# A change to a kernel

A Trainium2 kernel in Tile. Each change is traced through the code before it is run; then its result is given, and at the end why.

## The inputs

The reference program's inputs, by name, type and shape:

~~~text
x: float32 [64, 128, 128]
ctx_1024: float32 [64, 77, 128]
L0_xattn_norm1_w: float32 [128]
L0_xattn_norm1_b: float32 [128]
L0_xattn_norm2_w: float32 [128]
L0_xattn_norm2_b: float32 [128]
L0_xattn_norm3_w: float32 [128]
L0_xattn_norm3_b: float32 [128]
L0_xattn_gamma1: float32 [128]
L0_xattn_gamma2: float32 [128]
L0_xattn_fc1_w: float32 [4, 128]
L0_xattn_fc1_b: float32 [4]
L0_xattn_fc2_w: float32 [128, 4]
L0_xattn_fc2_b: float32 [128]
L1_xattn_gamma: float32 [128]
L1_xattn_beta: float32 [128]
L2_xattn_sa_ln_g: float32 [128]
L2_xattn_sa_ln_b: float32 [128]
L2_xattn_sa_in_w: float32 [384, 128]
L2_xattn_sa_in_b: float32 [384]
L2_xattn_sa_out_w: float32 [128, 128]
L2_xattn_sa_out_b: float32 [128]
L2_xattn_ca_q_ln_g: float32 [128]
L2_xattn_ca_q_ln_b: float32 [128]
L2_xattn_ca_kv_ln_g: float32 [128]
L2_xattn_ca_kv_ln_b: float32 [128]
L2_xattn_ca_in_w: float32 [384, 128]
L2_xattn_ca_in_b: float32 [384]
L2_xattn_ca_out_w: float32 [128, 128]
L2_xattn_ca_out_b: float32 [128]
L2_xattn_moe_ln_g: float32 [128]
L2_xattn_moe_ln_b: float32 [128]
L2_xattn_router_w: float32 [8, 128]
L2_xattn_router_b: float32 [8]
L2_xattn_e_fc1_w: float32 [8, 512, 128]
L2_xattn_e_fc1_b: float32 [8, 512]
L2_xattn_e_fc2_w: float32 [8, 128, 512]
L2_xattn_e_fc2_b: float32 [8, 128]
L3_xattn_Wq_s: float32 [16, 128, 8]
L3_xattn_bq_s: float32 [16, 8]
L3_xattn_Wk_s: float32 [16, 128, 8]
L3_xattn_bk_s: float32 [16, 8]
L3_xattn_Wv_s: float32 [16, 128, 8]
L3_xattn_bv_s: float32 [16, 8]
L3_xattn_Wo_s: float32 [128, 128]
L3_xattn_bo_s: float32 [128]
L3_xattn_Wq_c: float32 [16, 128, 8]
L3_xattn_bq_c: float32 [16, 8]
L3_xattn_Wk_c: float32 [16, 128, 8]
L3_xattn_bk_c: float32 [16, 8]
L3_xattn_Wv_c: float32 [16, 128, 8]
L3_xattn_bv_c: float32 [16, 8]
L3_xattn_Wo_c: float32 [128, 128]
L3_xattn_bo_c: float32 [128]
L3_xattn_W1: float32 [128, 512]
L3_xattn_b1: float32 [512]
L3_xattn_W2: float32 [512, 128]
L3_xattn_b2: float32 [128]
L3_xattn_g1: float32 [128]
L3_xattn_be1: float32 [128]
L3_xattn_g2: float32 [128]
L3_xattn_be2: float32 [128]
L3_xattn_g3: float32 [128]
L3_xattn_be3: float32 [128]
~~~

## The kernel

This version passes the check below.

~~~python
from contextlib import ExitStack
import concourse.bass as bass
import concourse.tile as tile
from concourse import mybir
from concourse._compat import with_exitstack
from concourse.masks import make_causal_mask, make_identity
F32 = mybir.dt.float32
BF16 = mybir.dt.bfloat16
AF = mybir.ActivationFunctionType
ALU = mybir.AluOpType
AX = mybir.AxisListType
PSUM = bass.MemoryType.PSUM
P = 128
NH = 16
DH = 8
NJ = 4
B = 64
SK = 77
NB = 4
NE = 8
NC = 4
SG = 2
NCOL = SG * NB
NT = (2 * P * NCOL + NE * (P - 1)) // P
NL = 3
EPS = 1e-5
MASKED = -1e30
MATS = [
    "2s_q", "2s_k", "2s_v", "2s_o", "2c_q", "2c_k", "2c_v", "2c_o",
    "3s_q", "3s_k", "3s_v", "3s_o", "3c_q", "3c_k", "3c_v", "3c_o",
]
COLS = [
    "n1_w", "n1_b", "n2_w", "n2_b", "sa_g", "sa_b", "caq_g", "caq_b", "cakv_g", "cakv_b",
    "moe_g", "moe_b", "2s_bq", "2s_bk", "2c_bq", "2c_bk", "3s_bq", "3s_bk", "3c_bq", "3c_bk", "fc1_b",
    "n3_w", "n3_b",
]
ROWS = [
    "n2_w", "n2_b", "n3_w", "n3_b", "gamma1", "gamma2", "fc2_b", "l1_g", "l1_b",
    "2s_bv", "2s_bo", "2c_bv", "2c_bo", "3s_bv", "3s_bo", "3c_bv", "3c_bo",
    "ff_b2", "g1", "be1", "g2", "be2", "g3", "be3",
]
def bc(ap, axis, n):
    ap = ap.unsqueeze(axis)
    shape = list(ap.shape)
    shape[axis] = n
    return ap.to_broadcast(shape)
def interleave(*gens):
    gens = [g for g in gens if g is not None]
    while gens:
        for g in list(gens):
            if next(g, "end") == "end":
                gens.remove(g)
@with_exitstack
def tile_xattn_chain(
    ctx: ExitStack,
    tc: tile.TileContext,
    x: bass.AP,
    context: bass.AP,
    mats: bass.AP,
    cols: bass.AP,
    rows: bass.AP,
    fc1: bass.AP,
    fc2: bass.AP,
    router: bass.AP,
    router_b: bass.AP,
    moe_w1: bass.AP,
    moe_b1: bass.AP,
    moe_w2: bass.AP,
    moe_b2: bass.AP,
    ff_w1: bass.AP,
    ff_b1: bass.AP,
    ff_w2: bass.AP,
    out: bass.AP,
):
    nc = tc.nc
    V, S, G, T = nc.vector, nc.scalar, nc.gpsimd, nc.tensor
    const = ctx.enter_context(tc.tile_pool(name="const", bufs=1))
    io = ctx.enter_context(tc.tile_pool(name="io", bufs=2))
    keep = ctx.enter_context(tc.tile_pool(name="keep", bufs=2))
    work = ctx.enter_context(tc.tile_pool(name="work", bufs=2))
    attn = ctx.enter_context(tc.tile_pool(name="attn", bufs=3))
    small = ctx.enter_context(tc.tile_pool(name="small", bufs=4))
    sets = ctx.enter_context(tc.tile_pool(name="sets", bufs=2))
    dram = ctx.enter_context(tc.tile_pool(name="dram", bufs=1, space=bass.MemoryType.DRAM))
    ps1 = ctx.enter_context(tc.tile_pool(name="ps1", bufs=3, space=PSUM))
    pso = ctx.enter_context(tc.tile_pool(name="pso", bufs=1, space=PSUM))
    ps4 = ctx.enter_context(tc.tile_pool(name="ps4", bufs=1, space=PSUM))
    def bank():
        return ps1.tile([P, 512], F32, tag="bank", name="bank")
    def banks():
        return ps4.tile([P, 4, 512], F32, tag="banks", name="banks")
    def load(t):
        X = io.tile([P, NB, P], F32, tag="X", name="X")
        nc.sync.dma_start(out=X, in_=x[t * NB : (t + 1) * NB].rearrange("b q d -> q b d"))
        C = io.tile([SK, NB, P + 1], F32, tag="C", name="C")
        nc.sync.dma_start(out=C[:, :, 0:P], in_=context[t * NB : (t + 1) * NB].rearrange("b q d -> q b d"))
        V.memset(C[:, :, P : P + 1], 1.0)
        return {"t": t, "X": X, "C": C}
    states = [load(0)]
    col_sb = const.tile([P, len(COLS)], F32, name="col_sb")
    nc.scalar.dma_start(out=col_sb, in_=cols)
    row_sb = const.tile([P, len(ROWS), P], F32, name="row_sb")
    nc.scalar.dma_start(out=row_sb, in_=rows.rearrange("r d -> (r d)").partition_broadcast(P))
    fc1_sb = const.tile([P, 4], F32, name="fc1_sb")
    nc.scalar.dma_start(out=fc1_sb, in_=fc1)
    fc2_sb = const.tile([4, P], F32, name="fc2_sb")
    nc.scalar.dma_start(out=fc2_sb, in_=fc2)
    mat_sb = const.tile([P, len(MATS), P], F32, name="mat_sb")
    nc.scalar.dma_start(out=mat_sb, in_=mats.rearrange("m p d -> p m d"))
    router_sb = const.tile([P, NE], F32, name="router_sb")
    nc.scalar.dma_start(out=router_sb, in_=router)
    router_b_sb = const.tile([P, NE], F32, name="router_b_sb")
    nc.scalar.dma_start(out=router_b_sb, in_=router_b.partition_broadcast(P))
    moe_b1_sb = const.tile([P, NE, NC], F32, name="moe_b1_sb")
    nc.scalar.dma_start(out=moe_b1_sb.rearrange("p e c -> p (e c)"), in_=moe_b1)
    moe_b2_sb = const.tile([NE, P], F32, name="moe_b2_sb")
    nc.scalar.dma_start(out=moe_b2_sb, in_=moe_b2)
    ff_b1_sb = const.tile([P, NC], F32, name="ff_b1_sb")
    nc.scalar.dma_start(out=ff_b1_sb, in_=ff_b1)
    ff_w1_sb = const.tile([P, 512], F32, name="ff_w1_sb")
    nc.scalar.dma_start(out=ff_w1_sb, in_=ff_w1)
    ff_w2_sb = const.tile([P, NC, P], F32, name="ff_w2_sb")
    nc.scalar.dma_start(out=ff_w2_sb, in_=ff_w2)
    col = {n: col_sb[:, i : i + 1] for i, n in enumerate(COLS)}
    row = {n: row_sb[:, i, :] for i, n in enumerate(ROWS)}
    mat = {n: mat_sb[:, i, :] for i, n in enumerate(MATS)}
    ident = const.tile([P, P], F32, name="ident")
    make_identity(nc, ident)
    ident16 = const.tile([P, P], BF16, name="ident16")
    V.tensor_copy(ident16, ident)
    byf = const.tile([P, 4], F32, name="byf")
    byf_ps = bank()
    for k, n_ in enumerate(("g1", "be1", "g2", "be2")):
        T.transpose(byf_ps[:, k * P : (k + 1) * P], row[n_], ident)
        V.tensor_copy(byf[:, k : k + 1], byf_ps[:, k * P : k * P + 1])
        col[n_] = byf[:, k : k + 1]
    for n_, m_ in (("be1", "3c_bo"), ("be2", "ff_b2")):
        V.tensor_tensor(row[n_], row[n_], row[m_], ALU.add)
    hmask = const.tile([P, NJ], F32, name="hmask")
    V.tensor_reduce(hmask, ident.rearrange("p (g j d) -> p j g d", j=NJ, d=DH), AX.XY, ALU.add)
    kbias = {}
    for n in ("2s", "2c", "3s", "3c"):
        kb = const.tile([P, NJ], F32, name=f"kb_{n}")
        V.tensor_scalar(kb, hmask, col[f"{n}_bk"], None, ALU.mult)
        kbias[n] = kb
    causal = const.tile([P, P], F32, name="causal")
    make_causal_mask(nc, causal, MASKED)
    causal16 = const.tile([P, NJ, P], BF16, name="causal16")
    V.tensor_copy(causal16, bc(causal, 1, NJ))
    jmask = const.tile([P, NJ], F32, name="jmask")
    V.tensor_reduce(jmask, ident.rearrange("p (r j) -> p j r", j=NJ), AX.X, ALU.add)
    mhalf = const.tile([P, NB], F32, name="mhalf")
    V.memset(mhalf, -0.5)
    below = const.tile([P, NE, NE], F32, name="below")
    V.memset(below, 0.0)
    for e in range(1, NE):
        V.memset(below[:, e, 0:e], 1.0)
    upto = const.tile([P, NE, NE], F32, name="upto")
    V.memset(upto, 0.0)
    for e in range(NE):
        V.memset(upto[:, e, 0 : e + 1], 1.0)
    ones = const.tile([P, P], F32, name="ones")
    V.memset(ones, 1.0)
    ones16 = const.tile([P, P], BF16, name="ones16")
    V.tensor_copy(ones16, ones)
    earlier = const.tile([P, P], BF16, name="earlier")
    V.tensor_scalar(earlier, causal, 0.0, None, ALU.is_lt)
    iota_i = const.tile([P, NT + 2], mybir.dt.int32, name="iota_i")
    G.iota(iota_i[:, 0:NT], [[1, NT]], base=0, channel_multiplier=0)
    G.iota(iota_i[:, NT : NT + 1], [[1, 1]], base=0, channel_multiplier=1)
    iota_f = const.tile([P, NT + 2], F32, name="iota_f")
    V.tensor_copy(iota_f[:, 0 : NT + 1], iota_i[:, 0 : NT + 1])
    tile_no, part_no, quarter_no = iota_f[:, 0:NT], iota_f[:, NT : NT + 1], iota_f[:, NT + 1 : NT + 2]
    for k in range(4):
        rows_k = slice(32 * k, 32 * k + 32)
        V.tensor_scalar(quarter_no[rows_k], part_no[rows_k], -32.0 * k, None, ALU.add)
    tile_rows = const.tile([P, NCOL], F32, name="tile_rows")
    V.tensor_scalar(tile_rows, tile_no[:, :NCOL], float(P), None, ALU.mult)
    b1s = const.tile([96, P], BF16, name="b1s")
    b1_ps = bank()
    T.transpose(b1_ps[:32, :P], moe_b1_sb.rearrange("p e c -> p (e c)"), ident)
    rest = work.tile([32, P], F32, tag="e2", name="rest", bufs=1)
    V.tensor_copy(b1s[0:32], b1_ps[:32, :P])
    V.tensor_tensor(rest, b1_ps[:32, :P], b1s[0:32], ALU.subtract)
    part16 = work.tile([32, P], BF16, tag="e1", name="part16", bufs=1)
    V.tensor_copy(part16, rest)
    V.tensor_copy(b1s[32:64], part16)
    V.tensor_tensor(rest, rest, part16, ALU.subtract)
    V.tensor_copy(b1s[64:96], rest)
    for c in range(1, NC):
        V.scalar_tensor_tensor(quarter_no, jmask[:, c : c + 1], -float(c), quarter_no, ALU.mult, ALU.add)
    V.tensor_scalar(quarter_no, quarter_no, 0.25, None, ALU.mult)
    sums = []
    for i in range(2):
        b = const.tile([P, NCOL // 2 + NCOL, NE], F32, name=f"sums{i}")
        V.memset(b[:, 0 : NCOL // 2, :], 0.0)
        sums.append(b)
    n_sets = x.shape[0] // NCOL
    sent, answered = [], []
    zero = work.tile([P, NL, P], F32, tag="ye", name="zero", bufs=2)
    V.memset(zero, 0.0)
    for i in range(n_sets):
        sent.append(dram.tile([NT * P, P], F32, name=f"sent{i}"))
        answered.append(dram.tile([NT * P, P], F32, name=f"answered{i}"))
        for k in range(0, NT, NL):
            nl = min(NL, NT - k)
            nc.sync.dma_start(
                out=sent[i][k * P : (k + nl) * P].rearrange("(a p) d -> p a d", p=P), in_=zero[:, :nl]
            )
    n = x.shape[0] // NB
    later_x = [dram.tile([P, NB * P], F32, name=f"later_x{t}") for t in range(n)]
    later_c = [dram.tile([P, NB * SK], F32, name=f"later_c{t}") for t in range(n)]
    vpads = []
    for i in range(2):
        vp = const.tile([P, NB, NH // 2, 64], F32, name=f"vpad{i}")
        V.memset(vp, 0.0)
        for at in (DH, 48 + DH):
            V.memset(vp[:, :, :, at : at + 1], 1.0)
        vpads.append(vp)
    recent = {}
    def normalize(src, p=P, pool=work, tag="xh", bufs=None):
        st = small.tile([P, NB, 6], F32, tag="st", name="st")
        mv = small.tile([P, NB, 2], F32, tag="mv", name="mv")
        for b in range(NB):
            V.bn_stats(st[:p, b, :], src[:, b, :])
        for b in range(NB):
            V.bn_aggr(mv[:p, b, :], st[:p, b, :])
        ve = small.tile([P, NB], F32, tag="ve", name="ve")
        V.tensor_scalar(ve[:p], mv[:p, :, 1], EPS, None, ALU.add)
        rs = small.tile([P, NB], F32, tag="rs", name="rs")
        G.tensor_tensor(rs[:p], ve[:p], mhalf[:p], ALU.pow)
        xh = pool.tile([P, NB, P], F32, tag=tag, name=tag, bufs=bufs)
        for b in range(NB):
            V.tensor_scalar(
                xh[:p, b, :], src[:, b, :], mv[:p, b, 0:1], rs[:p, b : b + 1], ALU.subtract, ALU.mult
            )
        return xh[:p]
    def affine(dst, xh, g, b, last=V):
        V.tensor_tensor(dst, xh, bc(row[g], 1, NB), ALU.mult)
        last.tensor_tensor(dst, dst, bc(row[b], 1, NB), ALU.add)
    def transposed(src, p=P):
        ps = bank()
        for b in range(NB):
            T.transpose(ps[:, b * p : (b + 1) * p], src[:, b, :], ident[:p, :p])
        return ps[:, : NB * p]
    def affine_t(xh, g, b, p=P, **where):
        pool, tag = where.get("pool", work), where.get("tag", "tT")
        dst = pool.tile([P, NB * p], F32, tag=tag, name=tag, bufs=where.get("bufs"))
        S.activation(dst, transposed(xh, p), AF.Identity, bias=col[b], scale=col[g])
        return dst
    def copy_t(src, p=P, **where):
        pool, tag = where.get("pool", work), where.get("tag", "tT")
        dst = pool.tile([P, NB * p], F32, tag=tag, name=tag, bufs=where.get("bufs"))
        S.copy(dst, transposed(src, p))
        return dst
    def softmax1(ps, nk, scale):
        m = small.tile([P, NB], F32, tag="m1", name="m1")
        V.tensor_reduce(m, ps, AX.X, ALU.max)
        pr = work.tile([P, NB, nk], F32, tag="pr", name="pr", bufs=1)
        V.tensor_tensor(pr, ps, bc(m, 2, nk), ALU.subtract)
        S.activation(pr, pr, AF.Exp, scale=scale)
        s = small.tile([P, NB], F32, tag="s1", name="s1")
        V.tensor_reduce(s, pr, AX.X, ALU.add)
        r = small.tile([P, NB], F32, tag="r1", name="r1")
        V.reciprocal(r, s)
        return pr, r
    def probs_t(pr, nk):
        ps = bank()
        for b in range(NB):
            T.transpose(ps[:nk, b * P : (b + 1) * P], pr[:, b, :], ident)
        pt = work.tile([P, NB, P], F32, tag="pt", name="pt", bufs=1)
        S.copy(pt[:nk].rearrange("k b q -> k (b q)"), ps[:nk])
        return pt[:nk]
    def mha(n, lane, qT, kT, nk, resid, dst, is_causal=False):
        ps = bank()
        T.matmul(ps, lhsT=mat[f"{n}_q"], rhs=qT, start=True, stop=True)
        QT = work.tile([P, NB, P], F32, tag="QT", name="QT")
        S.activation(QT.rearrange("p b q -> p (b q)"), ps, AF.Identity, bias=col[f"{n}_bq"])
        ps = bank()
        T.matmul(ps[:, : NB * nk], lhsT=mat[f"{n}_k"], rhs=kT, start=True, stop=True)
        KX = work.tile([P, NJ, NB, P], F32, tag="KX", name="KX")
        src = ps[:, : NB * nk].rearrange("p (b k) -> p b k", b=NB)
        for j in range(2):
            V.tensor_scalar(
                KX[:, j, :, :nk], src, hmask[:, j : j + 1], kbias[n][:, j : j + 1], ALU.mult, ALU.add
            )
        for j in range(2, NJ):
            S.activation(
                KX[:, j, :, :nk], src, AF.Identity, bias=kbias[n][:, j : j + 1], scale=hmask[:, j : j + 1]
            )
        ps = bank()
        for b in range(NB):
            T.matmul(
                ps[:nk, b * P : (b + 1) * P], lhsT=kT[:, b * nk : (b + 1) * nk], rhs=mat[f"{n}_v"],
                start=True, stop=True,
            )
        vp = vpads[lane]
        for k, at in enumerate((0, 48)):
            V.tensor_tensor(
                vp[:nk, :, :, at : at + DH],
                ps[:nk].rearrange("k (b h i d) -> k b h i d", b=NB, i=2, d=DH)[:, :, :, k],
                bc(row[f"{n}_bv"][:nk], 1, NB).rearrange("k b (h i d) -> k b h i d", i=2, d=DH)[:, :, :, k],
                ALU.add,
            )
        if resid is not None:
            G.tensor_tensor(dst, resid, bc(row[f"{n}_bo"], 1, NB), ALU.add)
        yield
        O = work.tile([P, NB, P], F32, tag="O", name="O")
        def softmax(b):
            sc = banks()
            if is_causal:
                for g in range(4):
                    T.matmul(
                        sc[:, g, :], lhsT=ident16, rhs=causal16.rearrange("p j k -> p (j k)"),
                        start=True, stop=False,
                    )
            for g in range(4):
                part = slice(32 * g, 32 * g + 32)
                T.matmul(
                    sc[:, g, : NJ * nk].rearrange("q (j k) -> q j k", j=NJ),
                    lhsT=QT[part, b, :], rhs=KX[part, :, b, :nk],
                    start=not is_causal, stop=True,
                )
            halves = []
            for half in range(2):
                scores = sc[:, 2 * half : 2 * half + 2, : NJ * nk].rearrange("q i (j k) -> q i j k", j=NJ)
                m = small.tile([P, 2, NJ], F32, tag="m", name="m")
                recent["max"] = V.tensor_reduce(m, scores, AX.X, ALU.max)
                pr = attn.tile([P, 2, NJ, nk], F32, tag="pr", name="pr", bufs=4)
                V.tensor_tensor(pr, scores, bc(m, 3, nk), ALU.subtract)
                S.activation(pr, pr, AF.Exp, scale=DH**-0.5)
                halves.append(pr)
            return halves
        def turned(pr):
            pT = attn.tile([P, 2, NJ, P], F32, tag="pT", name="pT")
            for i in range(2):
                pt = bank()
                for j in range(NJ):
                    T.transpose(pt[:nk, j * P : (j + 1) * P], pr[:, i, j, :], ident)
                S.copy(pT[:nk, i].rearrange("k j q -> k (j q)"), pt[:nk])
            return pT
        def weighted(b, half, pT, po):
            for k in range(2):
                for g in range(4):
                    T.matmul(
                        po[32 * g : 32 * g + 32, half * P : half * P + P],
                        lhsT=vp[:nk, b, 4 * half + g, 32 * k : 32 * k + 32], rhs=pT[:nk, g // 2, g % 2 * 2 + k, :],
                        start=k == 0, stop=k == 1,
                    )
        def divided(b, po):
            oT = work.tile([P, 2, P], F32, tag="oT", name="oT")
            S.copy(oT.rearrange("p r q -> p (r q)"), po)
            on = bank()
            for r in range(2):
                T.transpose(on[:, r * P : (r + 1) * P], oT[:, r, :], ident)
            heads = on[:, 0 : 2 * P].rearrange("q (h c) -> q h c", c=16)
            rs = small.tile([P, NH], F32, tag="rs16", name="rs16")
            V.reciprocal(rs, heads[:, :, DH])
            V.tensor_tensor(
                O[:, b, :].rearrange("q (h d) -> q h d", d=DH), heads[:, :, 0:DH], bc(rs, 2, DH), ALU.mult
            )
        probs, turns = {}, {}
        for i in range(NB + 2):
            if i < NB:
                probs[i] = softmax(i)
            if i >= 2:
                po = pso.tile([P, 2 * P], F32, tag="po", name="po")
            if 0 <= i - 1 < NB:
                halves = probs.pop(i - 1)
                turns[i - 1, 0] = turned(halves[0])
            if i >= 2:
                weighted(i - 2, 0, turns.pop((i - 2, 0)), po)
            if 0 <= i - 1 < NB:
                turns[i - 1, 1] = turned(halves[1])
            if i >= 2:
                weighted(i - 2, 1, turns.pop((i - 2, 1)), po)
                divided(i - 2, po)
            yield
        OT = copy_t(O)
        ps = bank()
        for b in range(NB):
            T.matmul(
                ps[:, b * P : (b + 1) * P], lhsT=OT[:, b * P : (b + 1) * P], rhs=mat[f"{n}_o"],
                start=True, stop=True,
            )
        V.tensor_tensor(dst, dst, ps.rearrange("q (b d) -> q b d", b=NB), ALU.add)
        yield
    def stream(name="xr"):
        return keep.tile([P, NB, P], F32, tag="xr", name=name, bufs=6)
    def front(st):
        X, C = st["X"], st["C"]
        Cx = C[:, :, 0:P]
        ch = normalize(Cx, SK)
        cps = transposed(ch, SK)
        nXT = work.tile([P, NB * SK], F32, tag="nXT", name="nXT", bufs=1)
        S.activation(nXT, cps, AF.Identity, bias=col["n1_b"], scale=col["n1_w"])
        kvT = work.tile([P, NB * SK], F32, tag="kvT", name="kvT", bufs=2)
        S.activation(kvT, cps, AF.Identity, bias=col["cakv_b"], scale=col["cakv_g"])
        CT = copy_t(Cx, SK, tag="CT", bufs=1)
        nc.sync.dma_start(out=later_c[st["t"]], in_=CT)
        ps = bank()
        for b in range(NB):
            T.matmul(ps[:SK, 4 * b : 4 * b + 4], lhsT=nXT[:, b * SK : (b + 1) * SK], rhs=fc1_sb, start=True, stop=True)
        v4 = small.tile([SK, NB, 4], F32, tag="v4", name="v4")
        V.tensor_copy(v4.rearrange("k b f -> k (b f)"), ps[:SK, : 4 * NB])
        yield
        kp = work.tile([SK, NB, P], F32, tag="e1", name="kp", bufs=1)
        V.tensor_scalar(kp, Cx, 0.0, None, ALU.min)
        S.activation(kp, kp, AF.Exp)
        kr = work.tile([SK, NB, P], F32, tag="e2", name="kr", bufs=1)
        S.activation(kr, Cx, AF.Relu)
        V.scalar_tensor_tensor(kp, kp, -1.0, kr, ALU.add, ALU.add)
        KV = work.tile([P, NB, P + 1], F32, tag="KV", name="KV", bufs=1)
        ps = banks()
        for b in range(NB):
            at = (b % 2) * (P + 1)
            T.matmul(ps[:, b // 2, at : at + P + 1], lhsT=kp[:, b, :], rhs=C[:, b, :], start=True, stop=True)
        S.copy(KV.rearrange("d (i b) e -> d i (b e)", i=2), ps[:, 0:2, : 2 * (P + 1)])
        yield
        xh = normalize(X)
        nF = work.tile([P, NB, P], F32, tag="nF", name="nF", bufs=1)
        affine(nF, xh, "n2_w", "n2_b", G)
        nFT = affine_t(xh, "n2_w", "n2_b")
        ps = bank()
        for b in range(NB):
            T.matmul(
                ps[:, b * SK : (b + 1) * SK], lhsT=nFT[:, b * P : (b + 1) * P], rhs=nXT[:, b * SK : (b + 1) * SK],
                start=True, stop=True,
            )
        pr, r = softmax1(ps[:, : NB * SK].rearrange("q (b k) -> q b k", b=NB), SK, P**-0.5)
        V.tensor_tensor(pr, pr, bc(r, 2, SK), ALU.mult)
        yield
        pt = probs_t(pr, SK)
        ps = bank()
        for b in range(NB):
            T.matmul(ps[:4, b * P : (b + 1) * P], lhsT=v4[:, b, :], rhs=pt[:, b, :], start=True, stop=True)
        h4 = work.tile([4, NB * P], F32, tag="e2", name="h4", bufs=1)
        S.activation(h4, ps[:4], AF.Gelu, bias=col["fc1_b"][:4])
        ps = bank()
        for b in range(NB):
            T.matmul(ps[:, b * P : (b + 1) * P], lhsT=h4[:, b * P : (b + 1) * P], rhs=fc2_sb, start=True, stop=True)
        ca = work.tile([P, NB, P], F32, tag="ca", name="ca", bufs=1)
        V.tensor_tensor(ca, ps.rearrange("q (b d) -> q b d", b=NB), bc(row["fc2_b"], 1, NB), ALU.add)
        yield
        xh = normalize(ca)
        nxT = affine_t(xh, "n3_w", "n3_b")
        nx = work.tile([P, NB, P], F32, tag="nx", name="nx", bufs=1)
        affine(nx, xh, "n3_w", "n3_b")
        ps = bank()
        for b in range(NB):
            one = nxT[:, b * P : (b + 1) * P]
            T.matmul(ps[:, b * P : (b + 1) * P], lhsT=one, rhs=one, start=True, stop=True)
        pr, r = softmax1(ps.rearrange("q (b k) -> q b k", b=NB), P, P**-0.5)
        yield
        pt = probs_t(pr, P)
        ps = bank()
        for b in range(NB):
            T.matmul(ps[:, b * P : (b + 1) * P], lhsT=pt[:, b, :], rhs=nx[:, b, :], start=True, stop=True)
        x0 = stream("x0")
        for b in range(NB):
            V.scalar_tensor_tensor(
                x0[:, b, :], ps[:, b * P : (b + 1) * P], r[:, b : b + 1], row["gamma1"], ALU.mult, ALU.mult
            )
        V.tensor_tensor(x0, x0, ca, ALU.add)
        V.tensor_tensor(x0, x0, bc(row["gamma2"], 1, NB), ALU.mult)
        V.tensor_tensor(x0, x0, nF, ALU.add)
        yield
        ps = transposed(x0)
        qp = work.tile([P, NB * P], F32, tag="e1", name="qp", bufs=1)
        V.tensor_scalar(qp, ps, 0.0, None, ALU.min)
        qr = work.tile([P, NB * P], F32, tag="e2", name="qr", bufs=1)
        S.activation(qr, ps, AF.Relu)
        S.activation(qp, qp, AF.Exp)
        V.scalar_tensor_tensor(qp, qp, -1.0, qr, ALU.add, ALU.add)
        ps = banks()
        for b in range(NB):
            at = (b % 2) * (P + 1)
            T.matmul(
                ps[:, b // 2, at : at + P + 1], lhsT=qp[:, b * P : (b + 1) * P], rhs=KV[:, b, :],
                start=True, stop=True,
            )
        both = ps[:, 0:2, : 2 * (P + 1)].rearrange("q i (b e) -> q i b e", b=2)
        z = small.tile([P, 2, 2], F32, tag="z", name="z")
        V.tensor_scalar(z, both[:, :, :, P], 1e-6, None, ALU.add)
        V.reciprocal(z, z)
        xa = work.tile([P, NB, P], F32, tag="e2", name="xa", bufs=1)
        for b in range(NB):
            V.scalar_tensor_tensor(
                xa[:, b, :], both[:, b // 2, b % 2, 0:P], z[:, b // 2, b % 2 : b % 2 + 1], x0[:, b, :],
                ALU.mult, ALU.add,
            )
        x1 = stream("x1")
        affine(x1, normalize(xa), "l1_g", "l1_b")
        st["kvT"], st["x1"] = kvT, x1
        yield
    def middle(st, lane):
        kvT, x1 = st["kvT"], st["x1"]
        qT = affine_t(normalize(x1), "sa_g", "sa_b")
        x2 = stream("x2")
        yield from mha("2s", lane, qT, qT, P, x1, x2)
        qT = affine_t(normalize(x2), "caq_g", "caq_b")
        x3 = stream("x3")
        yield from mha("2c", lane, qT, kvT, SK, x2, x3)
        xh = normalize(x3, pool=keep, tag="xm", bufs=SG + 1)
        hT = affine_t(xh, "moe_g", "moe_b")
        ps = bank()
        for b in range(NB):
            T.matmul(ps[:, b * NE : (b + 1) * NE], lhsT=hT[:, b * P : (b + 1) * P], rhs=router_sb, start=True, stop=True)
        lg = small.tile([P, NB, NE], F32, tag="lg", name="lg")
        V.tensor_tensor(
            lg, ps[:, : NB * NE].rearrange("q (b e) -> q b e", b=NB), bc(router_b_sb, 1, NB), ALU.add
        )
        others, own = bc(lg, 2, NE), bc(lg, 3, NE)
        ge = small.tile([P, NB, NE, NE], F32, tag="ge", name="ge", bufs=1)
        V.tensor_tensor(ge, others, own, ALU.is_ge)
        V.tensor_tensor(ge, ge, bc(below, 1, NB), ALU.mult)
        gt = small.tile([P, NB, NE, NE], F32, tag="gt", name="gt", bufs=1)
        V.tensor_tensor(gt, others, own, ALU.is_gt)
        V.tensor_tensor(ge, ge, gt, ALU.max)
        at = st["t"] % SG * NB
        rank, gate = st["set"]["rank"][:, at : at + NB, :], st["set"]["gate"][:, at : at + NB, :]
        V.tensor_reduce(rank, ge, AX.X, ALU.add)
        top = small.tile([P, NB], F32, tag="top", name="top")
        V.tensor_reduce(top, lg, AX.X, ALU.max)
        V.tensor_tensor(gate, lg, bc(top, 2, NE), ALU.subtract)
        S.activation(gate, gate, AF.Exp)
        V.scalar_tensor_tensor(
            gate.rearrange("q b e -> q (b e)"), rank.rearrange("q b e -> q (b e)"), 2.0,
            gate.rearrange("q b e -> q (b e)"), ALU.is_lt, ALU.mult,
        )
        V.tensor_reduce(top, gate, AX.X, ALU.add)
        V.reciprocal(top, top)
        V.tensor_tensor(gate, gate, bc(top, 2, NE), ALU.mult)
        yield
        ps = bank()
        for b in range(NB):
            T.transpose(ps[:NE, b * P : (b + 1) * P], gate[:, b, :], ident)
        gT = work.tile([NE, NB * P], F32, tag="y", name="gT", bufs=2)
        V.tensor_copy(gT, ps[:NE])
        ps = bank()
        for b in range(NB):
            T.matmul(ps[:, b * P : (b + 1) * P], lhsT=gT[:, b * P : (b + 1) * P], rhs=moe_b2_sb, start=True, stop=True)
        x3b = work.tile([P, NB, P], F32, tag="y", name="x3b", bufs=2)
        V.tensor_tensor(x3b, x3, ps.rearrange("q (b d) -> q b d", b=NB), ALU.add)
        yield
        nc.sync.dma_start(out=later_x[st["t"]], in_=x3b.rearrange("q b d -> q (b d)"))
        st["xh"] = xh
    def hidden(hT, w1, b1, func):
        h1 = []
        for c in range(NC):
            h1.append(work.tile([P, NB * P], F32, tag="h1", name="h1", bufs=4))
            ps = bank()
            T.matmul(ps, lhsT=w1[:, c * P : (c + 1) * P], rhs=hT, start=True, stop=True)
            S.activation(h1[c], ps, func, bias=b1[:, c : c + 1])
        return h1
    def back(h1, w2):
        ps = bank()
        for b in range(NB):
            for c in range(NC):
                T.matmul(
                    ps[:, b * P : (b + 1) * P], lhsT=h1[c][:, b * P : (b + 1) * P], rhs=w2[:, c, :],
                    start=c == 0, stop=c == NC - 1,
                )
        return ps.rearrange("q (b d) -> q b d", b=NB)
    def new_set():
        return {
            n: sets.tile([P, NCOL, NE], F32, tag=n, name=n) for n in ("rank", "gate")
        }
    def dispatch(i):
        se = states[i * SG]["set"]
        rank, gate = se["rank"], se["gate"]
        first = sets.tile([P, NCOL, NE], F32, tag="first", name="first", bufs=1)
        V.tensor_scalar(first, rank, 1.0, None, ALU.is_lt)
        took = sets.tile([P, NCOL, NE], F32, tag="took", name="took", bufs=1)
        V.tensor_scalar(took, rank, 2.0, None, ALU.is_lt)
        took16 = sets.tile([P, NCOL, NE], BF16, tag="took16", name="took16", bufs=1)
        V.tensor_copy(took16, took)
        lead, step = NCOL // 2, 1
        V.tensor_copy(sums[0][:, lead:, :], took)
        src = 0
        while step < NCOL:
            V.tensor_tensor(
                sums[1 - src][:, lead:, :], sums[src][:, lead:, :], sums[src][:, lead - step : lead - step + NCOL, :], ALU.add
            )
            src, step = 1 - src, 2 * step
        upto16 = sets.tile([P, NCOL + 1, NE], BF16, tag="upto16", name="upto16", bufs=1)
        V.tensor_copy(upto16, sums[src][:, lead - 1 :, :])
        yield
        ps = bank()
        before, count = ps[:, 0 : NCOL * NE], ps[:, NCOL * NE : NCOL * NE + NE]
        T.matmul(before, lhsT=earlier, rhs=took16.rearrange("p c e -> p (c e)"), start=True, stop=False)
        T.matmul(before, lhsT=ones16, rhs=upto16[:, 0:NCOL, :].rearrange("p c e -> p (c e)"), start=False, stop=True)
        T.matmul(count, lhsT=ones16, rhs=upto16[:, NCOL, :], start=True, stop=True)
        full = sets.tile([P, NE, NCOL], F32, tag="full", name="full", bufs=1)
        V.tensor_tensor(full, bc(count, 2, NCOL), bc(tile_rows, 1, NE), ALU.is_gt)
        tiles = small.tile([P, NE], F32, tag="tiles", name="tiles")
        V.tensor_reduce(tiles, full, AX.X, ALU.add)
        ends = small.tile([P, NE, NE], F32, tag="ends", name="ends", bufs=1)
        V.tensor_tensor(ends, bc(tiles, 1, NE), upto, ALU.mult)
        end = small.tile([P, NE], F32, tag="end", name="end")
        V.tensor_reduce(end, ends, AX.X, ALU.add)
        begin = small.tile([P, NE], F32, tag="begin", name="begin")
        V.tensor_tensor(begin, end, tiles, ALU.subtract)
        V.tensor_scalar(begin, begin, float(P), None, ALU.mult)
        row_no = sets.tile([P, NCOL, NE], F32, tag="row_no", name="row_no", bufs=1)
        V.tensor_tensor(
            row_no, before.rearrange("p (c e) -> p c e", e=NE), bc(begin, 1, NCOL), ALU.add
        )
        V.tensor_tensor(took, took, first, ALU.subtract)
        where = sets.tile([P, 2, NCOL], F32, tag="where", name="where", bufs=1)
        gates = sets.tile([P, 2, NCOL], F32, tag="gates", name="gates", bufs=3)
        for k, mask in enumerate((first, took)):
            V.tensor_tensor(full.rearrange("p e c -> p (e c)"), mask.rearrange("p c e -> p (c e)"), row_no.rearrange("p c e -> p (c e)"), ALU.mult)
            V.tensor_reduce(where[:, k, :], full.rearrange("p e c -> p (e c)").rearrange("p (c e) -> p c e", e=NE), AX.X, ALU.add)
            V.tensor_tensor(mask, mask, gate, ALU.mult)
            V.tensor_reduce(gates[:, k, :], mask, AX.X, ALU.add)
        rows_i = sets.tile([P, 2, NCOL], mybir.dt.int32, tag="rows_i", name="rows_i", bufs=3)
        V.tensor_copy(rows_i, where)
        yield
        past = sets.tile([P, NT, NE], BF16, tag="past", name="past", bufs=1)
        V.tensor_tensor(past, bc(tile_no, 2, NE), bc(end, 1, NT), ALU.is_ge)
        expert = sets.tile([P, NT], F32, tag="expert", name="expert", bufs=1)
        V.tensor_reduce(expert, past, AX.X, ALU.add)
        V.tensor_scalar(expert, expert, float(NE - 1), None, ALU.min)
        picks = sets.tile([96, NT, NC], BF16, tag="picks", name="picks")
        V.scalar_tensor_tensor(
            picks, bc(expert[:96], 2, NC), quarter_no[:96], bc(jmask[:96], 1, NT), ALU.is_equal, ALU.mult
        )
        weights_i = sets.tile([P, NT], mybir.dt.int32, tag="weights_i", name="weights_i")
        V.tensor_copy(weights_i, expert)
        writes, per = [], 2 if i < n_sets - 1 else 4
        for c in range(NCOL):
            for k in range(2):
                w = G.indirect_dma_start(
                    out=sent[i], out_offset=bass.IndirectOffsetOnAxis(ap=rows_i[:, k, c : c + 1], axis=0),
                    in_=states[i * SG + c // NB]["xh"][:, c % NB, :], in_offset=None,
                )
                for other in writes:
                    tc.declare_no_dep(w.ins, other.ins, reason="different rows")
                if len(writes) % per == 0 and writes:
                    tc.add_manual_dep(
                        w.ins, recent["max"].ins.name,
                        mybir.DependencyInfo(mybir.DependencyClass.Sync, mybir.DependencyReason.DATA), reason="pace",
                    )
                writes.append(w)
                if len(writes) % per == 0:
                    yield
        se.update(gates=gates, rows_i=rows_i, picks=picks, weights_i=weights_i, writes=writes)
    def experts(i):
        se = states[i * SG]["set"]
        for k in range(0, NT, NL):
            nl = min(NL, NT - k)
            rows_k = slice(k * P, (k + nl) * P)
            xe = work.tile([P, NL, P], F32, tag="xe", name="xe", bufs=2)
            r = nc.sync.dma_start(out=xe[:, :nl], in_=sent[i][rows_k].rearrange("(a p) d -> p a d", p=P))
            if k == 0:
                for w in se["writes"]:
                    tc.add_manual_dep(r.ins, w.ins.name, mybir.DependencyInfo(mybir.DependencyClass.Sync, mybir.DependencyReason.DATA), reason="rows")
            ps = bank()
            for a in range(nl):
                T.transpose(ps[:, a * P : (a + 1) * P], xe[:, a, :], ident)
            xT = work.tile([P, NL * P], F32, tag="xT", name="xT", bufs=2)
            S.activation(xT[:, : nl * P], ps[:, : nl * P], AF.Identity, bias=col["moe_b"], scale=col["moe_g"])
            eo = bank()
            for a in range(nl):
                we = work.tile([P, 2, NC, P], F32, tag="we", name="we", bufs=3)
                e = nc.sync.value_load(se["weights_i"][0:1, k + a : k + a + 1], min_val=0, max_val=NE - 1)
                nc.sync.dma_start(
                    out=we[:, 0].rearrange("p c d -> p (c d)"), in_=moe_w1[:, bass.DynSlice(e, 1), :].rearrange("p e f -> p (e f)")
                )
                nc.sync.dma_start(
                    out=we[:, 1].rearrange("p c d -> p (c d)"),
                    in_=moe_w2[:, bass.DynSlice(e, 1)].rearrange("p e c d -> p (e c d)"),
                )
                ps = bank()
                T.matmul(
                    ps.rearrange("p (c q) -> p c q", c=NC), lhsT=b1s, rhs=bc(se["picks"][:, k + a, :], 2, P),
                    start=True, stop=False,
                )
                for c in range(NC):
                    T.matmul(
                        ps[:, c * P : (c + 1) * P], lhsT=we[:, 0, c, :], rhs=xT[:, a * P : (a + 1) * P],
                        start=False, stop=c == NC - 1,
                    )
                he = work.tile([P, NC, P], F32, tag="h1", name="he", bufs=4)
                S.activation(he.rearrange("p c q -> p (c q)"), ps, AF.Gelu)
                for c in range(NC):
                    T.matmul(
                        eo[:, a * P : (a + 1) * P], lhsT=he[:, c, :], rhs=we[:, 1, c, :], start=c == 0, stop=c == NC - 1
                    )
                if a < nl - 1:
                    yield
            ye = work.tile([P, NL, P], F32, tag="ye", name="ye", bufs=2)
            V.tensor_copy(ye[:, :nl].rearrange("p a d -> p (a d)"), eo[:, : nl * P])
            nc.sync.dma_start(out=answered[i][rows_k].rearrange("(a p) d -> p a d", p=P), in_=ye[:, :nl])
            yield
    def second_half(st, lane):
        t = st["t"]
        i = t // SG
        x4 = stream("x4")
        nc.sync.dma_start(out=x4.rearrange("q b d -> q (b d)"), in_=later_x[t])
        CT = work.tile([P, NB * SK], F32, tag="CTr", name="CTr", bufs=2)
        nc.sync.dma_start(out=CT, in_=later_c[t])
        se = st["set"]
        for b in range(NB):
            c = t % SG * NB + b
            for k in range(2):
                ans = work.tile([P, P], F32, tag="ans", name="ans", bufs=3)
                G.indirect_dma_start(
                    out=ans, out_offset=None, in_=answered[i],
                    in_offset=bass.IndirectOffsetOnAxis(ap=se["rows_i"][:, k, c : c + 1], axis=0),
                )
                V.scalar_tensor_tensor(
                    x4[:, b, :], ans, se["gates"][:, k, c : c + 1], x4[:, b, :], ALU.mult, ALU.add
                )
        yield
        xT = copy_t(x4)
        xs = stream("xs")
        yield from mha("3s", lane, xT, xT, P, x4, xs, is_causal=True)
        xh = normalize(xs)
        xT = affine_t(xh, "g1", "be1")
        xs = stream("xs")
        affine(xs, xh, "g1", "be1")
        yield from mha("3c", lane, xT, CT, SK, None, xs)
        xh = normalize(xs)
        xT = affine_t(xh, "g2", "be2")
        xs = stream("xs")
        affine(xs, xh, "g2", "be2")
        h1 = hidden(xT, ff_w1_sb, ff_b1_sb, AF.Relu)
        V.tensor_tensor(xs, xs, back(h1, ff_w2_sb), ALU.add)
        y = work.tile([P, NB, P], F32, tag="y", name="y", bufs=2)
        affine(y, normalize(xs), "g3", "be3", G)
        nc.sync.dma_start(out=out[t * NB : (t + 1) * NB].rearrange("b q d -> q b d"), in_=y)
        yield
    def begun(t):
        while len(states) < min(n, t + 2):
            states.append(load(len(states)))
        states[t]["set"] = states[t - t % SG]["set"] if t % SG else new_set()
        return front(states[t])
    def beside(a, b):
        gens = [a, b]
        while gens:
            for g in list(gens):
                if next(g, "end") == "end":
                    gens.remove(g)
            yield
    done, sent_sets, answered_sets = [], [], []
    def firsts():
        yield from begun(0)
        for t in range(n):
            yield from beside(middle(states[t], 0), begun(t + 1) if t + 1 < n else iter(()))
            done.append(t)
    def sends():
        for i in range(n_sets):
            while (i + 1) * SG - 1 not in done:
                yield
            yield from dispatch(i)
            sent_sets.append(i)
    def seconds():
        for i in range(n_sets):
            while i not in sent_sets:
                yield
            yield from experts(i)
            answered_sets.append(i)
    first, send, second, thirds, t = firsts(), sends(), seconds(), {}, 0
    step = 0
    while t < n or thirds:
        ahead = next(first, "end") != "end"
        next(send, None)
        if step % 2 == 0 or not ahead:
            next(second, None)
        for lane in (1, 0):
            if lane not in thirds and t < n and t // SG in answered_sets and (lane or not ahead):
                thirds[lane] = second_half(states[t], lane)
                t += 1
            if lane in thirds and next(thirds[lane], "end") == "end":
                del thirds[lane]
        step += 1
_OUTS = [((B, P, P), "float32")]
def _laid_out(i):
    import numpy as np
    i = {k: np.asarray(v) for k, v in i.items()}
    L0, L1, L2, L3 = "L0_xattn_", "L1_xattn_", "L2_xattn_", "L3_xattn_"
    mats, cols, rows = {}, {}, {}
    for n, w in (("2s", "sa"), ("2c", "ca")):
        for k, part in enumerate("qkv"):
            mats[f"{n}_{part}"] = i[f"{L2}{w}_in_w"][k * P : (k + 1) * P].T
            (rows if part == "v" else cols)[f"{n}_b{part}"] = i[f"{L2}{w}_in_b"][k * P : (k + 1) * P]
        mats[f"{n}_o"] = i[f"{L2}{w}_out_w"].T
        rows[f"{n}_bo"] = i[f"{L2}{w}_out_b"]
    for n, w in (("3s", "s"), ("3c", "c")):
        for part in "qkv":
            mats[f"{n}_{part}"] = i[f"{L3}W{part}_{w}"].transpose(1, 0, 2).reshape(P, P)
            (rows if part == "v" else cols)[f"{n}_b{part}"] = i[f"{L3}b{part}_{w}"].reshape(P)
        mats[f"{n}_o"] = i[f"{L3}Wo_{w}"]
        rows[f"{n}_bo"] = i[f"{L3}bo_{w}"]
    for n in ("1", "2", "3"):
        for d in (cols, rows):
            d[f"n{n}_w"], d[f"n{n}_b"] = i[f"{L0}norm{n}_w"], i[f"{L0}norm{n}_b"]
        rows[f"g{n}"], rows[f"be{n}"] = i[f"{L3}g{n}"], i[f"{L3}be{n}"]
    for n, w in (("sa", "sa_ln"), ("caq", "ca_q_ln"), ("cakv", "ca_kv_ln"), ("moe", "moe_ln")):
        cols[f"{n}_g"], cols[f"{n}_b"] = i[f"{L2}{w}_g"], i[f"{L2}{w}_b"]
    cols["fc1_b"] = np.pad(i[f"{L0}fc1_b"], (0, P - 4))
    rows["gamma1"], rows["gamma2"], rows["fc2_b"] = i[f"{L0}gamma1"], i[f"{L0}gamma2"], i[f"{L0}fc2_b"]
    rows["l1_g"], rows["l1_b"], rows["ff_b2"] = i[f"{L1}gamma"], i[f"{L1}beta"], i[f"{L3}b2"]
    return {
        "x": i["x"],
        "context": i["ctx_1024"],
        "mats": np.stack([mats[n] for n in MATS]),
        "cols": np.stack([cols[n] for n in COLS], axis=1),
        "rows": np.stack([rows[n] for n in ROWS]),
        "fc1": i[f"{L0}fc1_w"].T,
        "fc2": i[f"{L0}fc2_w"].T,
        "router": i[f"{L2}router_w"].T,
        "router_b": i[f"{L2}router_b"],
        "moe_w1": i[f"{L2}e_fc1_w"].transpose(2, 0, 1),
        "moe_b1": i[f"{L2}e_fc1_b"].reshape(NE * NC, P).T,
        "moe_w2": i[f"{L2}e_fc2_w"].reshape(NE, P, NC, P).transpose(3, 0, 2, 1),
        "moe_b2": i[f"{L2}e_fc2_b"],
        "ff_w1": i[f"{L3}W1"],
        "ff_b1": i[f"{L3}b1"].reshape(NC, P).T,
        "ff_w2": i[f"{L3}W2"].reshape(NC, P, P).transpose(1, 0, 2),
    }
def kernel(**inputs):
    import numpy as _np
    import concourse.bacc as _bacc
    import concourse.tile as _tile
    from concourse import mybir as _mybir
    from concourse.bass_utils import run_bass_kernel_spmd as _run
    nc = _bacc.Bacc("TRN2", target_bir_lowering=False, num_devices=1)
    arrays, args = {}, []
    for name, a in _laid_out(inputs).items():
        a = _np.ascontiguousarray(a)
        arrays[f"in_{name}_dram"] = a
        args.append(nc.dram_tensor(f"in_{name}_dram", a.shape, _mybir.dt.from_np(a.dtype), kind="ExternalInput").ap())
    for i, (shape, dtype) in enumerate(_OUTS):
        dt = _mybir.dt.from_np(_np.dtype(dtype))
        args.append(nc.dram_tensor(f"out_{i}_dram", shape, dt, kind="ExternalOutput").ap())
    with _tile.TileContext(nc) as tc:
        tile_xattn_chain(tc, *args)
    r = _run(nc, [arrays], core_ids=[0])
    got = tuple(r.results[0][f"out_{i}_dram"] for i in range(len(_OUTS)))
    return got[0]
~~~

## The check

Each version is built for the chip and then run in the instruction-level simulator with its race detector on. The run must end, and the outputs must be finite and agree with the reference within bounds. A version can fail by a data race, a semaphore race, a deadlock, NaN or inf, wrong values, a read of memory that it has not written, or a refusal by the build. The simulator fills memory that was never written with NaN and refuses most reads of bytes that still belong to an earlier tile. Tile gives a tile its slot at its first write; tiles of one tag take their slots in the order in which the code first writes them, while other ready work may be reordered; a deadlock over slots is found when the kernel is built. The race detector takes semaphore waits and drains, with what follows from them, as order. Queue order serves between TensorE's matmuls and transposes, except in the row-tile case below; on another engine it does not order a compute instruction's write after an earlier compute instruction's read, whatever the distance. It also counts as data races, when nothing orders them, two engines on one PSUM bank and 32-partition quadrant, reads included; two matmuls from different row tiles of one tiling mode into one bank and quadrant; and two Pool instructions in which different Q7 cores both read or both write the same 16 partitions, the cores being counted from each operand's start partition. A wait on an engine's compute instruction covers its earlier compute instructions. Most reads of SBUF or PSUM bytes last written under another tensor's name are refused, padding included.

## Change 1, to the kernel above

~~~diff
--- before.py
+++ after.py
@@ -745,9 +745,18 @@
                     gens.remove(g)
             yield
     done, sent_sets, answered_sets = [], [], []
+    def second_group():
+        yield from begun(1)
+        yield from middle(states[1], 1)
+    def begun_late(t, steps):
+        for _ in range(steps):
+            yield
+        yield from begun(t)
     def firsts():
         yield from begun(0)
-        for t in range(n):
+        yield from beside(beside(middle(states[0], 0), second_group()), begun_late(2, 19))
+        done.extend(range(SG))
+        for t in range(2, n):
             yield from beside(middle(states[t], 0), begun(t + 1) if t + 1 < n else iter(()))
             done.append(t)
     def sends():
~~~

### Trace

1. Hunks, all in one region:
   - `second_group()` is new: `begun(1)`, then `middle(states[1], 1)`, so `vpads[1]` is used by group 1.
   - `begun_late(t, steps)` is new: `steps` empty yields, then `begun(t)`.
   - `firsts()` now runs middle 0, group 1 and a late front 2 beside each other. `done.extend(range(SG))` follows, and the loop starts at 2.
   - No tile, shape, tag, DMA or instruction form changes. Only emission order and the lane of middle 1 do.

2. Trip counts. B=64 and NB=4 give n=16, n_sets=8. `front` yields 7 times. `mha` yields 1 + 6 + 1 = 8, so `middle` yields 16 + 2 = 18 and ends on resume 19. Group 1 yields 7 + 18 = 25. Each nested `beside` advances its members once per round.

3. Who overlaps whom?
   - Rounds 1-7: middle 0 with front 1, as before.
   - Rounds 8-19: middle 0 with middle 1, since front 1 ends on resume 8 and middle 1 starts at once.
   - Round 20 onward: front 2 with middle 1. `begun_late` spends 19 yields, and middle 0 ended in round 19.

   In these rounds no three heavy streams run together.

4. Is `states` ready for each index? `begun(0)` fills states[0..1]. `begun(1)` loads states[2] and shares set 0. `middle(states[1], 1)` is evaluated only after front 1 has stored `kvT` and `x1`. `begun(2)` in round 20 loads states[3] and calls `new_set()`. The loop's first trip runs middle 2 with `begun(3)`, whose set comes from states[2]. No group is skipped or run twice.

5. Tags `X` and `C`, two slots: load 2 reuses group 0's slots, whose readers all came in front 0. Load 3 reuses group 1's, whose readers ended by round 7. `kvT`, two slots: kvT2 in round 20 needs kvT0, last read at middle 0's second `mha` start, round 9. Closed.

6. Tag `xr`, six slots. Middle 0 keeps at most two streams, middle 1 two, front 2 two, and no third runs before set 0 is answered. The bound is six even if all overlapped. Tag `xm` has 3 slots and takes xh0 and xh1, both held until dispatch 0; xh2 fits. xh3 waits for dispatch 0's sends, emitted within about 10 rounds of middle 2's 18. Same relation as before.

7. `QT`, `KX`, `O`, two slots. The order is QT(0,2s) round 1, QT(1,2s) round 8, QT(0,2c) round 9, QT(1,2c) round 16. Each needs a slot whose last reader is already emitted: scores of QT(0,2s) end round 5, of QT(1,2s) round 12.

8. Can `attn` deadlock with two attention streams? `pr` has 4 slots; two streams hold 2 + 2 across a yield, and the next `softmax` wants 2 more before its `turned` is emitted. The turn of the older halves does not depend on the waiting subtraction, so it can run as ready work and free slots. `pT` has 3 slots against 4 pending: the fourth waits for the first's `weighted`, which needs only `po`, `vp` and that `pT`. It takes no `bank`, so two blocked banks cannot stop it. `lane 1` thirds beside `middle` produce this same nesting, in that order of lanes.

9. Does `vpads[1]` carry wrong content? The memset and ones columns are set for both. Middle 1 writes `vp[:nk]` in columns at..at+DH only, leaving the ones at DH and 48+DH, and reads `vp[:nk]` only. Thirds on lane 1 start after set 0 is answered, and Tile's tracking orders their writes after the reads. Distinct lanes avoid the hazard of both streams overwriting one pad between yields.

10. Shared `rank` and `gate` tiles: middle 0 writes columns 0-3, middle 1 writes 4-7. `ge`, `gt` and `lg` are written and consumed inside one segment. `y` in round 18 and round 25 does not pile up.

11. Does `done` come too early? It is extended only after the whole `beside`, so both `xh` entries exist before `dispatch(0)`. `recent["max"]` always names an already emitted instruction, so the pace edge points backward.

12. Later phases: relative to dispatch 0 the schedule matches the earlier one, save perhaps one step of parity for `experts`. NT=23, so experts take about 46 steps against 38 per set. `gates` with 3 slots: its seventh reuse falls near third 9, whose reads need nothing from dispatch 7, so a slot wait resolves.

13. Weighing: operands and space are unchanged, and Tile supplies the semaphores. The riskiest item is the slot pressure of step 8, closed by `weighted` needing no new slot of `pT` or `bank`. Group 1's pad is safe through `vp = vpads[lane]` with lane 1. A slot deadlock remains the leftover risk; the forecast is a pass.

Verdict before the run: it passes the check (chance of passing: 88 in 100).

### Result

The version passed the check. It also gave the right result on a Trainium2 chip.

## Why change 1 passed

A near version deadlocked:

~~~text
DeadlockException: Deadlock detected!
Tile nXT_412 (needed by I-413, InstActivation from kernel.py::396) is waiting for a slot of tag 'nXT' (without tag= or offset=, a tile's tag is its name) of pool 'work' (bufs=1); all of that tag's slots are held by nXT_369.
Tile nF_520 (needed by I-521, InstTensorTensor from kernel.py::239) is waiting for a slot of tag 'nF' (without tag= or offset=, a tile's tag is its name) of pool 'work' (bufs=1); all of that tag's slots are held by nF_476.
[cut]
~~~

From that version to this one:

~~~diff
--- before.py
+++ after.py
@@ -746,4 +746,7 @@
             yield
     done, sent_sets, answered_sets = [], [], []
+    def second_group():
+        yield from begun(1)
+        yield from middle(states[1], 1)
     def begun_late(t, steps):
         for _ in range(steps):
@@ -751,6 +754,6 @@
         yield from begun(t)
     def firsts():
-        yield from beside(begun(0), begun(1))
-        yield from beside(beside(middle(states[0], 0), middle(states[1], 1)), begun_late(2, 12))
+        yield from begun(0)
+        yield from beside(beside(middle(states[0], 0), second_group()), begun_late(2, 19))
         done.extend(range(SG))
         for t in range(2, n):
~~~

The place that could most easily break is the front, whose tags `nXT`, `nF`, `KV` and `banks` have one slot each. `front` writes `nXT` before its first yield and reads it before its third; `KV` is written before the second yield and read before the seventh.

The near version ran `beside(begun(0), begun(1))`. Its message shows the second front's tiles, nXT_412 and nF_520, waiting for slots held by nXT_369 and nF_476. The rest is cut. The code closes a cycle through the reported `nXT` wait. The second front's `v4` matmul is the first write of a `bank` tile and reads the waiting `nXT`. The first front's last reader of `nXT` writes a `bank` tile that comes later in the code, so it cannot get its slot first. The code shows a second cycle, which the printed part of the message does not name: the second front's `banks` tile cannot drain through `S.copy(KV...)` until its `KV` gets the slot. That slot frees only after the first front's matmul with `rhs=KV[:, b, :]`, which itself needs a `banks` slot.

Here `yield from begun(0)` finishes first. Front 1 then runs in rounds 1 to 8 beside `middle(states[0], 0)`. `second_group` starts middle 1 only after front 1 ends, and `begun_late(2, 19)` starts front 2 in round 20. No two fronts overlap, so every reader of a single-slot front tile is emitted before the next first write. The deciding rule, that same-tag tiles take slots in code order and a slot cycle is found at build, comes from the stated check and the message.

The trace in hindsight. Step 3 decided it: its rounds keep the fronts apart. No step drew the consequence for the one-slot tags `nXT`, `nF` and `KV`; the slot checks went to other tags.

Step 12 is false at "its seventh reuse": eight `gates` tiles in three slots make five reuses. The last takes dispatch 4's slot, read by thirds 8 and 9.

Step 8 is incomplete. `weighted` takes no `bank`, but `po` has one slot, freed by the other stream's `divided`. The pass settles the slot doubt of steps 8 and 13 for this build. The other counts hold: 7, 8 and 18 yields, rounds 9, 16, 18 and 25, NT=23, 46 against 38 steps.

To carry over. When a change interleaves generators that share pools, list each tag with `bufs=1` whose tile lives across a yield, and check by round number that no second copy of that generator writes it before the first one's last reader is emitted.
